# A change to a kernel

A Trainium2 kernel in Tile for eight cores. Each change is traced through the code before it is run; then its result is given, and at the end why.

## The inputs

From the reference program:

~~~python
kernel_name = 'mk_adj_preln_d4_adj_256_f066d0'
~~~

The reference program's inputs, by name, type and shape, before any split over the cores:

~~~text
x: bfloat16 [128, 64, 256]
adj: bfloat16 [64, 64]
L0_gnn_Wg0: bfloat16 [256, 256]
L0_gnn_bg0: bfloat16 [256]
L0_gnn_Wg1: bfloat16 [256, 256]
L0_gnn_bg1: bfloat16 [256]
L0_gnn_Wih: bfloat16 [4, 1024, 256]
L0_gnn_Whh: bfloat16 [4, 1024, 256]
L0_gnn_bih: bfloat16 [4, 1024]
L0_gnn_bhh: bfloat16 [4, 1024]
L1_gnn_W1: bfloat16 [512, 256]
L1_gnn_b1: bfloat16 [512]
L1_gnn_g1: bfloat16 [512]
L1_gnn_be1: bfloat16 [512]
L1_gnn_W2: bfloat16 [256, 512]
L1_gnn_b2: bfloat16 [256]
L1_gnn_g2: bfloat16 [256]
L1_gnn_be2: bfloat16 [256]
L2_gnn_W: bfloat16 [3, 256, 256]
L2_gnn_bias: bfloat16 [256]
L3_gnn_Wqkv: bfloat16 [256, 768]
L3_gnn_Wo: bfloat16 [256, 256]
~~~

## The kernel

This version passes the check below.

~~~python
from concourse import bass, mybir
from concourse.masks import make_identity
AX = ("core_a", "core_b", "hbm")
F32 = mybir.dt.float32
BF = mybir.dt.bfloat16
ACT = mybir.ActivationFunctionType
ALU = mybir.AluOpType
GROUPS = [list(range(8))]
T = 64
NT = 8
EPS = 1e-5
BIG = 1e30
def input_shard_spec():
    return {
        "x": (AX, None, None),
        "L0_gnn_Wih": (None, AX, None),
        "L0_gnn_Whh": (None, AX, None),
    }
def kernel(tc, ins, outs):
    nc = tc.nc
    PE, DVE, SC, PO = nc.tensor, nc.vector, nc.scalar, nc.gpsimd
    out = outs[0]
    with (
        tc.sbuf_pool(name="const", bufs=1) as cp,
        tc.sbuf_pool(name="work", bufs=1) as wp,
        tc.sbuf_pool(name="rot", bufs=4) as rp,
        tc.psum_pool(name="ps", bufs=8) as pp,
    ):
        def bank(name="bank"):
            return pp.tile([128, 512], F32, name=name, tag="bank")
        def bankb(name="bankb"):
            return pp.tile([128, 1024], BF, name=name, tag="bank")
        SC.preload_act_table_set("natural_log_exp_and_others")
        xb = wp.tile([128, NT, 256], BF, name="xb")
        xsrc = ins["x"][:, :, :].rearrange("(n two) t d -> (two t) n d", two=2)
        wnat = wp.tile([128, 2, 4, 256], BF, name="wnat")
        nc.sync.dma_start(out=xb[:, 0:2], in_=xsrc[:, 0:2])
        nc.scalar.dma_start(out=wnat[:, 0, 0:2], in_=ins["L0_gnn_Wih"][0:2].rearrange("p g k -> g p k"))
        nc.sync.dma_start(out=wnat[:, 1, 1:2], in_=ins["L0_gnn_Whh"][1:2].rearrange("p g k -> g p k"))
        abd = cp.tile([128, 128], BF, name="abd")
        DVE.memset(abd[:], 0.0)
        nc.scalar.dma_start(out=abd[0:64, 0:64], in_=ins["adj"][:, :])
        nc.scalar.dma_start(out=abd[64:128, 64:128], in_=ins["adj"][:, :])
        def load(name, shape, src, eng=None):
            t = cp.tile(shape, BF, name=name)
            (eng or nc.sync).dma_start(out=t[:], in_=src)
            return t
        nc.sync.dma_start(out=xb[:, 2:8], in_=xsrc[:, 2:8])
        wg0 = load("wg0", [128, 2, 256], ins["L0_gnn_Wg0"][:, :].rearrange("(k p) o -> p k o", p=128))
        bg0 = load("bg0", [1, 256], ins["L0_gnn_bg0"][:].unsqueeze(0))
        nc.sync.dma_start(out=wnat[:, 0, 2:4], in_=ins["L0_gnn_Wih"][2:4].rearrange("p g k -> g p k"))
        nc.sync.dma_start(out=wnat[:, 1, 2:4], in_=ins["L0_gnn_Whh"][2:4].rearrange("p g k -> g p k"))
        wg1 = load("wg1", [128, 2, 256], ins["L0_gnn_Wg1"][:, :].rearrange("(k p) o -> p k o", p=128))
        bg1 = load("bg1", [1, 256], ins["L0_gnn_bg1"][:].unsqueeze(0))
        bihn = load("bihn", [32, 128], ins["L0_gnn_bih"][:, :].rearrange("p (c f) -> (p c) f", f=128))
        bhhn = load("bhhn", [32, 128], ins["L0_gnn_bhh"][:, :].rearrange("p (c f) -> (p c) f", f=128))
        idf = cp.tile([128, 128], F32, name="idf")
        make_identity(nc, idf[:])
        idb = cp.tile([128, 128], BF, name="idb")
        DVE.tensor_copy(idb[:], idf[:])
        ones = cp.tile([128, 128], BF, name="ones")
        DVE.memset(ones[:], 1.0)
        epst = cp.tile([128, 1], F32, name="epst")
        DVE.memset(epst[:], EPS)
        adjT = cp.tile([128, 128], BF, name="adjT")
        pt = bankb()
        PE.transpose(pt[:, 0:128], abd[:], idb[:])
        DVE.tensor_copy(adjT[:], pt[:, 0:128])
        rs = cp.tile([1, 4, 128], BF, name="rs")
        pr = bank()
        PE.matmul(pr[0:1, 0:128], ones[:, 0:1], adjT[:], start=True, stop=True)
        for i in range(4):
            DVE.tensor_copy(rs[0:1, i], pr[0:1, 0:128])
        wmine = [wp.tile([128, 768], BF, name="wm0"), wp.tile([128, 1024], BF, name="wm1")]
        wall = [wp.tile([128, 8, 768], BF, name="wall0", tag="big0", padded_shape=[128, 8, 1024]), wp.tile([128, 8, 1024], BF, name="wall1", tag="big1")]
        wcol = {}
        col = 0
        for p in (0, 1):
            for m in (0, 1):
                if p == 0 and m == 1:
                    continue
                for kh in range(2):
                    wcol[p, m, kh] = (0, col)
                    col += 128
        col = 0
        for p in (2, 3):
            for m in (0, 1):
                for kh in range(2):
                    wcol[p, m, kh] = (1, col)
                    col += 128
        def share(ti, evac):
            items = [(k, v[1]) for k, v in wcol.items() if v[0] == ti]
            ps = bankb()
            for (p, m, kh), c in items:
                PE.transpose(ps[:, c : c + 128], wnat[:, m, p, kh * 128 : (kh + 1) * 128], idb[:])
            n = 128 * len(items)
            evac(wmine[ti][:], ps[:, 0:n])
            with tc.collective(replica_groups=GROUPS, shared_outs=[wall[ti][:]], sems=1) as cc:
                (recv,) = cc.sems
                cc.remote_dma_broadcast_einops(wall[ti][:], wmine[ti][:], remote_sem=recv, repeat="R p f -> S p R f")
                cc.wait_inc(recv, 16, acquire=[wall[ti][:]])
        with tc.high_priority():
            share(0, SC.copy)
            share(1, SC.copy)
        def late(name, shape, src):
            t = cp.tile(shape, BF, name=name)
            flat = t[:] if len(shape) == 2 else t[:].rearrange({3: "p a b -> p (a b)", 4: "p a b c -> p (a b c)"}[len(shape)])
            PO.tensor_copy(flat[0:1, 0:1], wall[1][0:1, 0, 0:1])
            nc.sync.dma_start(out=t[:], in_=src)
            return t
        w1n = late("w1n", [128, 4, 256], ins["L1_gnn_W1"][:, :].rearrange("(c p) d -> p c d", p=128))
        w2n = late("w2n", [128, 2, 512], ins["L1_gnn_W2"][:, :].rearrange("(c p) d -> p c d", p=128))
        wqkv = late("wqkv", [128, 2, 768], ins["L3_gnn_Wqkv"][:, :].rearrange("(c p) d -> p c d", p=128))
        won = late("won", [128, 2, 256], ins["L3_gnn_Wo"][:, :].rearrange("(c p) d -> p c d", p=128))
        wl2 = late("wl2", [128, 3, 2, 256], ins["L2_gnn_W"][:, :, :].rearrange("k (c p) d -> p k c d", p=128))
        b2r = cp.tile([1, 256], BF, name="b2r")
        nc.sync.dma_start(out=b2r[:], in_=ins["L2_gnn_bias"][:].unsqueeze(0))
        gbn = cp.tile([12, 128], BF, name="gbn")
        nc.sync.dma_start(out=gbn[0:4], in_=ins["L1_gnn_g1"][:].rearrange("(c f) -> c f", f=128))
        nc.sync.dma_start(out=gbn[4:8], in_=ins["L1_gnn_be1"][:].rearrange("(c f) -> c f", f=128))
        nc.sync.dma_start(out=gbn[8:10], in_=ins["L1_gnn_g2"][:].rearrange("(c f) -> c f", f=128))
        nc.sync.dma_start(out=gbn[10:12], in_=ins["L1_gnn_be2"][:].rearrange("(c f) -> c f", f=128))
        def wT(p, m, blk, kh):
            ti, c = wcol[p, m, kh]
            return wall[ti][:, blk, c : c + 128]
        bsum = cp.tile([32, 128], F32, name="bsum")
        DVE.tensor_add(bsum[:], bihn[:], bhhn[:])
        bias = cp.tile([128, 32], F32, name="bias")
        pb = bank()
        PE.transpose(pb[:, 0:32], bsum[:], idf[0:32, 0:32])
        DVE.tensor_copy(bias[:], pb[:, 0:32])
        def ln_stats(xin):
            st = rp.tile([128, 2, 6], F32, name="lnst")
            mv = rp.tile([128, 2, 2], F32, name="lnmv")
            for j in range(2):
                DVE.bn_stats(st[:, j], xin[:, j])
                DVE.bn_aggr(mv[:, j], st[:, j])
            rstd = rp.tile([128, 2], F32, name="lnr")
            SC.activation(rstd[:], mv[:, :, 1], ACT.Ln, bias=epst[:])
            SC.activation(rstd[:], rstd[:], ACT.Exp, scale=-0.5)
            return mv, rstd
        def ln_center(xs, mv, dst):
            for j in range(2):
                DVE.tensor_scalar(dst[:, j], xs[:, j], mv[:, j, 0:1], 0.0, ALU.subtract, ALU.max)
        def scaled(mat, rstd, width, eng):
            outm = rp.tile([128, 2, width], BF, name="scm", tag=f"scm{width}")
            for j in range(2):
                eng.tensor_scalar_mul(outm[:, j], mat, rstd[:, j : j + 1])
            return outm
        def run(gens, skew):
            live, todo, r = [], list(gens), 0
            while todo or live:
                if todo and r % skew == 0:
                    live.append(todo.pop(0))
                for gen in list(live):
                    try:
                        next(gen)
                    except StopIteration:
                        live.remove(gen)
                r += 1
        X0 = wp.tile([128, 2, 1024], BF, name="X0")
        def agg(src, rhs, evac):
            ps = bank()
            for fh in range(2):
                for j in range(2):
                    PE.matmul(ps[:, fh * 256 + j * 128 : fh * 256 + (j + 1) * 128], src[:, j, fh * 128 : (fh + 1) * 128], rhs(j), start=True, stop=True)
            dst = rp.tile([128, 2, 256], BF, name="agd", tag="agd")
            evac(dst[:].rearrange("p a b -> p (a b)"), ps[:])
            return dst
        def gnn(u):
            xs = xb[:, 2 * u : 2 * u + 2]
            mv, rstd = ln_stats(xs)
            yield
            hn = rp.tile([128, 2, 256], BF, name="hn")
            ln_center(xs, mv, hn)
            ar = scaled(adjT[:], rstd, 128, PO)
            yield
            a1 = agg(hn, lambda j: ar[:, j], DVE.tensor_copy)
            yield
            ps = bank()
            for j in range(2):
                o = ps[:, j * 256 : (j + 1) * 256]
                for kh in range(2):
                    PE.matmul(o, a1[:, kh, j * 128 : (j + 1) * 128], wg0[:, kh], start=(kh == 0), stop=False)
                PE.matmul(o, rs[0:1, 0], bg0[0:1], start=False, stop=True)
            h1 = rp.tile([128, 2, 256], BF, name="h1")
            SC.activation(h1[:].rearrange("p a b -> p (a b)"), ps[:], ACT.Relu)
            yield
            a2 = agg(h1, lambda j: adjT[:], DVE.tensor_copy)
            yield
            ps = bank()
            for oh in range(2):
                o = ps[:, oh * 256 : (oh + 1) * 256]
                for kh in range(2):
                    PE.matmul(o, wg1[:, kh, oh * 128 : (oh + 1) * 128], a2[:, kh], start=(kh == 0), stop=False)
                PE.matmul(o, bg1[0:1, oh * 128 : (oh + 1) * 128], rs[0:1, 0:2].rearrange("p a b -> p (a b)"), start=False, stop=True)
            SC.activation(X0[:, :, u * 256 : (u + 1) * 256], ps[:].rearrange("p (a b) -> p a b", a=2), ACT.Relu)
            yield
        run([gnn(u) for u in range(4)], 2)
        An = cp.tile([128, 128], F32, name="An")
        DVE.tensor_add(An[:], abd[:], idf[:])
        AnT = cp.tile([128, 128], F32, name="AnT")
        DVE.tensor_add(AnT[:], adjT[:], idf[:])
        deg = cp.tile([128, 4], F32, name="deg")
        DVE.reduce_sum(deg[:, 0:1], An[:], axis=mybir.AxisListType.X)
        DVE.reduce_sum(deg[:, 1:2], AnT[:], axis=mybir.AxisListType.X)
        dg = cp.tile([128, 128], F32, name="dg")
        DVE.tensor_mul(dg[:], An[:], idf[:])
        DVE.reduce_sum(deg[:, 2:3], dg[:], axis=mybir.AxisListType.X)
        DVE.tensor_add(deg[:, 3:4], deg[:, 0:1], deg[:, 1:2])
        DVE.tensor_sub(deg[:, 3:4], deg[:, 3:4], deg[:, 2:3])
        dinv = cp.tile([128, 1], F32, name="dinv")
        SC.activation(dinv[:], deg[:, 3:4], ACT.Ln)
        SC.activation(dinv[:], dinv[:], ACT.Exp, scale=-0.5)
        DVE.tensor_scalar_mul(dg[:], idf[:], dinv[:])
        ps = bank()
        PE.matmul(ps[:, 0:128], An[:], dg[:], start=True, stop=True)
        AhT = cp.tile([128, 128], BF, name="AhT")
        DVE.tensor_scalar_mul(AhT[:], ps[:, 0:128], dinv[:])
        amask = cp.tile([128, 3, 128], BF, name="amask")
        DVE.tensor_mul(amask[:, 0], adjT[:], idb[:])
        PO.affine_select(out=amask[:, 1], in_=adjT[:], compare_op=ALU.is_gt, fill=0.0, base=0, pattern=[[-1, 128]], channel_multiplier=1)
        PO.affine_select(out=amask[:, 2], in_=adjT[:], compare_op=ALU.is_gt, fill=0.0, base=0, pattern=[[1, 128]], channel_multiplier=-1)
        nmask = cp.tile([128, 128], BF, name="nmask")
        DVE.tensor_scalar_mul(nmask[:], abd[:], -1.0)
        DVE.memset(nmask[64:128, 0:64], BIG)
        PO.affine_select(out=nmask[:], in_=nmask[:], compare_op=ALU.is_ge, fill=BIG, base=0, pattern=[[-1, 128]], channel_multiplier=1)
        H = wp.tile([128, 2, 16, T], BF, name="H")
        GI, GF, GG, GO = 0, 1, 2, 3
        last_tanh = [None]
        def lstm_step(p, s, b0, b1, xview, hprev, cst, hout):
            nw = T // p
            nb = b1 - b0
            N = nb * nw
            gates = [GI, GG, GF, GO] if s else [GI, GG, GO]
            act = {}
            for ga in gates:
                gt = rp.tile([128, 2, N], BF, name=f"g{ga}_{p}", tag=f"g{ga}", bufs=2, padded_shape=[128, 2, 512])
                act[ga] = gt
                per = 2 if 2 * N <= 512 else 1
                for h0_ in range(0, 2, per):
                    ps = bank()
                    first = True
                    todo = []
                    for m, rhs in ((0, xview), (1, hprev)):
                        if rhs is None:
                            continue
                        for hh in range(per):
                            for kh in range(2):
                                todo.append((m, hh, kh, rhs))
                    for i, (m, hh, kh, rhs) in enumerate(todo):
                        blk = ga * 2 + h0_ + hh
                        PE.matmul(
                            ps[:, hh * N : (hh + 1) * N], wT(p - 1, m, blk, kh), rhs(kh),
                            start=(i == 0), stop=(i == len(todo) - 1), skip_group_check=True,
                        )
                    for hh in range(per):
                        blk = ga * 2 + h0_ + hh
                        SC.activation(
                            gt[:, h0_ + hh], ps[:, hh * N : (hh + 1) * N],
                            ACT.Tanh if ga == GG else ACT.Sigmoid,
                            bias=bias[:, (p - 1) * 8 + blk : (p - 1) * 8 + blk + 1],
                        )
            c = rp.tile([128, 2, N], BF, name=f"c_{p}", tag="c", bufs=4, padded_shape=[128, 2, 512])
            if s:
                t1 = rp.tile([128, 2, N], BF, name=f"t1_{p}", tag="t1", bufs=2, padded_shape=[128, 2, 512])
                DVE.tensor_mul(t1[:], act[GI][:], act[GG][:])
                t2 = rp.tile([128, 2, N], BF, name=f"t2_{p}", tag="t2", bufs=2, padded_shape=[128, 2, 512])
                DVE.tensor_mul(t2[:], act[GF][:], cst[:])
                DVE.tensor_add(c[:], t1[:], t2[:])
            else:
                DVE.tensor_mul(c[:], act[GI][:], act[GG][:])
            th = rp.tile([128, 2, N], BF, name=f"th_{p}", tag="th", bufs=2, padded_shape=[128, 2, 512])
            last_tanh[0] = SC.activation(th[:], c[:], ACT.Tanh)
            hout(act[GO], th)
            return c
        def lstm(p, groups):
            nw = T // p
            state = [None] * len(groups)
            hp = [None] * len(groups)
            for s in range(p):
                for gi, (b0, b1) in enumerate(groups):
                    nb = b1 - b0
                    N = nb * nw
                    if p == 1:
                        def xview(kh, b0=b0, b1=b1):
                            return X0[:, kh, b0 * T : b1 * T]
                    else:
                        def xview(kh, b0=b0, b1=b1):
                            return H[:, kh, b0:b1, s : s + p * (nw - 1) + 1 : p]
                    hv = None
                    if s:
                        def hv(kh, t=hp[gi]):
                            return t[:, kh]
                    if s == p - 1:
                        def hout(o, th, b0=b0, b1=b1, nb=nb):
                            for kh in range(2):
                                dst = H[:, kh, b0:b1, p - 1 : p - 1 + p * (nw - 1) + 1 : p]
                                DVE.tensor_mul(
                                    dst, o[:, kh].rearrange("q (b w) -> q b w", b=nb),
                                    th[:, kh].rearrange("q (b w) -> q b w", b=nb),
                                )
                    else:
                        ht = rp.tile([128, 2, N], BF, name=f"h_{p}", tag="h", bufs=4, padded_shape=[128, 2, 256])
                        def hout(o, th, ht=ht):
                            DVE.tensor_mul(ht[:], o[:], th[:])
                    state[gi] = lstm_step(p, s, b0, b1, xview, hv, state[gi], hout)
                    if s < p - 1:
                        hp[gi] = ht
        two = [(0, 8), (8, 16)]
        lstm(1, two)
        lstm(2, two)
        w1T = cp.tile([128, 2, 512], BF, name="w1T")
        for dk in range(2):
            ps = bankb()
            for c in range(4):
                PE.transpose(ps[:, c * 128 : (c + 1) * 128], w1n[:, c, dk * 128 : (dk + 1) * 128], idb[:])
            DVE.tensor_copy(w1T[:, dk], ps[:, 0:512])
        w2T = cp.tile([128, 4, 256], BF, name="w2T")
        ps = bankb()
        for hk in range(4):
            for c in range(2):
                PE.transpose(ps[:, hk * 256 + c * 128 : hk * 256 + (c + 1) * 128], w2n[:, c, hk * 128 : (hk + 1) * 128], idb[:])
        DVE.tensor_copy(w2T[:].rearrange("p a b -> p (a b)"), ps[:])
        gb = cp.tile([128, 12], F32, name="gb")
        psb = bankb()
        PE.transpose(psb[:, 0:12], gbn[:], idb[0:12, 0:12])
        DVE.tensor_copy(gb[:], psb[:, 0:12])
        lstm(3, two)
        wqkT = cp.tile([128, 3, 2, 256], BF, name="wqkT")
        for m in range(3):
            ps = bankb()
            for ck in range(2):
                for ih in range(2):
                    PE.transpose(ps[:, ck * 256 + ih * 128 : ck * 256 + (ih + 1) * 128], wqkv[:, ih, m * 256 + ck * 128 : m * 256 + (ck + 1) * 128], idb[:])
            DVE.tensor_copy(wqkT[:, m].rearrange("p a b -> p (a b)"), ps[:, 0:512])
        Mneg = cp.tile([128, 2, 256], BF, name="Mneg")
        Wvo = cp.tile([128, 2, 256], BF, name="Wvo")
        ps = bank()
        for ih in range(2):
            for ck in range(2):
                PE.matmul(ps[:, ih * 256 : (ih + 1) * 256], wqkT[:, 0, ck, ih * 128 : (ih + 1) * 128], wqkT[:, 1, ck], start=(ck == 0), stop=(ck == 1))
        DVE.tensor_scalar_mul(Mneg[:].rearrange("p a b -> p (a b)"), ps[:], -1.0 / 16.0)
        ps = bank()
        for ih in range(2):
            for ck in range(2):
                PE.matmul(ps[:, ih * 256 : (ih + 1) * 256], wqkT[:, 2, ck, ih * 128 : (ih + 1) * 128], won[:, ck], start=(ck == 0), stop=(ck == 1))
        DVE.tensor_copy(Wvo[:].rearrange("p a b -> p (a b)"), ps[:])
        lstm(4, two)
        with tc.issue_after(last_tanh[0].ins):
            SC.preload_act_table_set("natural_log_exp_and_others")
        Hf = H[:].rearrange("p k b t -> p k (b t)")
        x1b = wp.tile([128, NT, 256], BF, name="x1b")
        ag = wp.tile([128, 2, 1024], BF, name="ag")
        z1 = wp.tile([128, 4, 1024], BF, name="z1")
        st1 = wp.tile([128, 4, 2, 6], F32, name="st1")
        def flat(t):
            return t.rearrange("p a b -> p (a b)")
        def tok_residual(xs, feat, u):
            ps = bank()
            PE.matmul(ps[:], idb[:], flat(xs), start=True, stop=False, skip_group_check=True)
            n = 0
            for j in range(2):
                tt = 2 * u + j
                for kh in range(2):
                    n += 1
                    PE.matmul(ps[:, j * 256 + kh * 128 : j * 256 + (kh + 1) * 128], feat(kh, tt), idb[:], start=False, stop=(n == 4), skip_group_check=True)
            return ps
        def l1(u):
            ps = tok_residual(xb[:, 2 * u : 2 * u + 2], lambda kh, tt: Hf[:, kh, tt * 128 : (tt + 1) * 128], u)
            xs = x1b[:, 2 * u : 2 * u + 2]
            SC.activation(flat(xs), ps[:], ACT.Copy)
            mv, rstd = ln_stats(ps[:].rearrange("p (a b) -> p a b", a=2))
            yield
            hn = rp.tile([128, 2, 256], BF, name="hn")
            ln_center(xs, mv, hn)
            ar = scaled(AhT[:], rstd, 128, PO)
            yield
            ps = bank()
            for fh in range(2):
                for j in range(2):
                    PE.matmul(ps[:, fh * 256 + j * 128 : fh * 256 + (j + 1) * 128], hn[:, j, fh * 128 : (fh + 1) * 128], ar[:, j], start=True, stop=True)
            (DVE.tensor_copy if u % 2 else SC.copy)(ag[:, :, u * 256 : (u + 1) * 256], ps[:].rearrange("p (a b) -> p a b", a=2))
            yield
            if u % 2:
                g = u // 2
                for c in range(4):
                    ps = bank()
                    for dk in range(2):
                        PE.matmul(ps[:], w1T[:, dk, c * 128 : (c + 1) * 128], ag[:, dk, g * 512 : (g + 1) * 512], start=(dk == 0), stop=(dk == 1))
                    DVE.bn_stats(st1[:, c, g], ps[:])
                    SC.activation(z1[:, c, g * 512 : (g + 1) * 512], ps[:], ACT.Copy)
                    yield
        run([l1(u) for u in range(4)], 1)
        def bn_exchange(st, nblk, goff, name):
            mine = wp.tile([128, nblk, 3], F32, name=f"mine{name}")
            PO.memset(mine[:], 1.0)
            for c in range(nblk):
                DVE.bn_aggr(mine[:, c, 1:3], flat(st[:, c]))
            ev = wp.tile([128, 8, nblk * 3], F32, name=f"ev{name}")
            with tc.collective(replica_groups=GROUPS, shared_outs=[ev[:]], sems=1) as cc:
                (recv,) = cc.sems
                cc.remote_dma_broadcast_einops(ev[:], flat(mine[:]), remote_sem=recv, repeat="R p f -> S p R f")
                cc.wait_inc(recv, 16, acquire=[ev[:]])
            gm = wp.tile([128, nblk, 2], F32, name=f"gm{name}")
            for c in range(nblk):
                DVE.bn_aggr(gm[:, c], ev[:, :, c * 3 : c * 3 + 3])
            r = wp.tile([128, nblk], F32, name=f"rs{name}")
            SC.activation(r[:], gm[:, :, 1], ACT.Ln, bias=epst[:])
            SC.activation(r[:], r[:], ACT.Exp, scale=-0.5)
            s = wp.tile([128, nblk], F32, name=f"sc{name}")
            nsh = wp.tile([128, nblk], F32, name=f"ns{name}")
            sh = wp.tile([128, nblk], F32, name=f"sh{name}")
            DVE.tensor_mul(s[:], r[:], gb[:, goff : goff + nblk])
            DVE.tensor_mul(nsh[:], gm[:, :, 0], s[:])
            DVE.tensor_sub(sh[:], gb[:, goff + nblk : goff + 2 * nblk], nsh[:])
            DVE.tensor_sub(nsh[:], nsh[:], gb[:, goff + nblk : goff + 2 * nblk])
            return s, sh, nsh
        s1, sh1, nsh1 = bn_exchange(st1, 4, 0, "a")
        z2ps = []
        st2 = wp.tile([128, 2, 2, 6], F32, name="st2")
        for g in range(2):
            gs = slice(g * 512, (g + 1) * 512)
            for c in range(4):
                if c == 3:
                    SC.activation(z1[:, c, gs], z1[:, c, gs], ACT.Relu, bias=sh1[:, c : c + 1], scale=s1[:, c : c + 1])
                else:
                    DVE.tensor_scalar(z1[:, c, gs], z1[:, c, gs], s1[:, c : c + 1], nsh1[:, c : c + 1], ALU.mult, ALU.max)
            for o in range(2):
                ps = bank()
                for c in range(4):
                    PE.matmul(ps[:], w2T[:, c, o * 128 : (o + 1) * 128], z1[:, c, gs], start=(c == 0), stop=(c == 3))
                DVE.bn_stats(st2[:, o, g], ps[:])
                z2ps.append((o, g, ps))
        s2, sh2, _ = bn_exchange(st2, 2, 8, "b")
        z2 = wp.tile([128, 2, 1024], BF, name="z2")
        for o, g, ps in z2ps:
            dst = z2[:, o, g * 512 : (g + 1) * 512]
            if o:
                SC.activation(dst, ps[:], ACT.Identity, bias=sh2[:, o : o + 1], scale=s2[:, o : o + 1])
            else:
                DVE.tensor_scalar(dst, ps[:], s2[:, o : o + 1], sh2[:, o : o + 1], ALU.mult, ALU.add)
        ob = [wp.tile([128, 4, 256], BF, name=f"ob{g}") for g in range(2)]
        every = [wp.tile([128, 8, 4 * 256], BF, name=f"every{g}", tag=f"big{g}") for g in range(2)]
        osrc = out[:, :, :].rearrange("(r n two) t d -> (two t) r n d", two=2, r=8)
        am = flat(amask[:])
        def tail(u):
            ps = tok_residual(x1b[:, 2 * u : 2 * u + 2], lambda kh, tt: z2[:, kh, tt * 128 : (tt + 1) * 128], u)
            x2 = rp.tile([128, 2, 256], BF, name="x2")
            SC.activation(flat(x2[:]), ps[:], ACT.Copy)
            mv, rstd = ln_stats(ps[:].rearrange("p (a b) -> p a b", a=2))
            yield
            hn = rp.tile([128, 2, 256], BF, name="hn")
            ln_center(x2, mv, hn)
            ar = scaled(am, rstd, 384, PO)
            yield
            gk = rp.tile([128, 2, 2, 384], BF, name="gk", bufs=2)
            for j in range(2):
                for fh in range(2):
                    ps = bank()
                    PE.matmul(ps[:, 0:384], hn[:, j, fh * 128 : (fh + 1) * 128], ar[:, j], start=True, stop=True)
                    (DVE.tensor_copy if fh else SC.copy)(gk[:, j, fh], ps[:, 0:384])
            yield
            ps = bank()
            PE.matmul(ps[:], idb[:], flat(x2[:]), start=True, stop=False, skip_group_check=True)
            for j in range(2):
                o = ps[:, j * 256 : (j + 1) * 256]
                for k in range(3):
                    for fh in range(2):
                        PE.matmul(o, gk[:, j, fh, k * 128 : (k + 1) * 128], wl2[:, k, fh], start=False, stop=False, skip_group_check=True)
                PE.matmul(o, ones[0:1, :], b2r[:], start=False, stop=(j == 1), skip_group_check=True)
            x3 = rp.tile([128, 2, 256], BF, name="x3")
            SC.activation(flat(x3[:]), ps[:], ACT.Copy)
            mv, rstd = ln_stats(ps[:].rearrange("p (a b) -> p a b", a=2))
            yield
            hn = rp.tile([128, 2, 256], BF, name="hn")
            ln_center(x3, mv, hn)
            dr = scaled(idb[:], rstd, 128, PO)
            yield
            ps = bank()
            for fh in range(2):
                for j in range(2):
                    PE.matmul(ps[:, fh * 256 + j * 128 : fh * 256 + (j + 1) * 128], hn[:, j, fh * 128 : (fh + 1) * 128], dr[:, j], start=True, stop=True)
            hT = rp.tile([128, 2, 256], BF, name="hT")
            SC.copy(flat(hT[:]), ps[:])
            yield
            ps = bank()
            for oh in range(2):
                for kh in range(2):
                    PE.matmul(ps[:, oh * 256 : (oh + 1) * 256], Mneg[:, kh, oh * 128 : (oh + 1) * 128], hT[:, kh], start=(kh == 0), stop=(kh == 1))
            gT = rp.tile([128, 2, 256], BF, name="gT")
            DVE.tensor_copy(flat(gT[:]), ps[:])
            ps = bank()
            for j in range(2):
                for kh in range(2):
                    PE.matmul(ps[:, j * 256 : (j + 1) * 256], hT[:, kh, j * 128 : (j + 1) * 128], Wvo[:, kh], start=(kh == 0), stop=(kh == 1))
            V = rp.tile([128, 2, 256], BF, name="V")
            SC.copy(flat(V[:]), ps[:])
            yield
            ps = bank()
            for j in range(2):
                o = ps[:, j * 128 : (j + 1) * 128]
                for kh in range(2):
                    PE.matmul(o, gT[:, kh, j * 128 : (j + 1) * 128], hT[:, kh, j * 128 : (j + 1) * 128], start=(kh == 0), stop=False)
                PE.matmul(o, idb[:], nmask[:], start=False, stop=True)
            nmax = rp.tile([128, 2], F32, name="nmax")
            DVE.tensor_reduce(nmax[:], ps[:, 0:256].rearrange("p (a b) -> p a b", a=2), axis=mybir.AxisListType.X, op=ALU.min)
            pe = rp.tile([128, 2, 128], BF, name="pexp")
            rsum = rp.tile([128, 2], F32, name="rsum")
            for j in range(2):
                SC.activation(pe[:, j], ps[:, j * 128 : (j + 1) * 128], ACT.Exp, bias=nmax[:, j : j + 1], scale=-1.0, accum_out=rsum[:, j : j + 1])
            rinv = rp.tile([128, 2], F32, name="rinv")
            DVE.reciprocal(rinv[:], rsum[:])
            yield
            ps = bankb()
            for j in range(2):
                PE.transpose(ps[:, j * 128 : (j + 1) * 128], pe[:, j], idb[:])
            peT = rp.tile([128, 2, 128], BF, name="peT")
            DVE.tensor_copy(flat(peT[:]), ps[:, 0:256])
            yield
            ps = bank()
            for j in range(2):
                PE.matmul(ps[:, j * 256 : (j + 1) * 256], peT[:, j], V[:, j], start=True, stop=True)
            g, jj = u // 2, (u % 2) * 2
            for j in range(2):
                DVE.scalar_tensor_tensor(ob[g][:, jj + j], ps[:, j * 256 : (j + 1) * 256], rinv[:, j : j + 1], x3[:, j], ALU.mult, ALU.add)
            if u % 2:
                with tc.collective(replica_groups=GROUPS, shared_outs=[every[g][:]], sems=1) as cc:
                    (recv,) = cc.sems
                    cc.remote_dma_broadcast_einops(every[g][:], flat(ob[g][:]), remote_sem=recv, repeat="R p f -> S p R f")
                    cc.wait_inc(recv, 16, acquire=[every[g][:]])
                for r in range(8):
                    nc.sync.dma_start(out=osrc[:, r, g * 4 : g * 4 + 4], in_=every[g][:, r].rearrange("p (n d) -> p n d", n=4))
            yield
        run([tail(u) for u in range(4)], 3)
~~~

## The check

Each version is built for the chip and then run in the instruction-level simulator with its race detector on. The run must end, and the outputs must be finite and agree with the reference within bounds. A version can fail by a data race, a semaphore race, a deadlock, NaN or inf, wrong values, a read of memory that it has not written, or a refusal by the build. The simulator fills memory that was never written with NaN and refuses most reads of bytes that still belong to an earlier tile. Tile gives a tile its slot at its first write; tiles of one tag take their slots in the order in which the code first writes them, while other ready work may be reordered; a deadlock over slots is found when the kernel is built. The race detector takes semaphore waits and drains, with what follows from them, as order. Queue order serves between TensorE's matmuls and transposes, except in the row-tile case below; on another engine it does not order a compute instruction's write after an earlier compute instruction's read, whatever the distance. It also counts as data races, when nothing orders them, two engines on one PSUM bank and 32-partition quadrant, reads included; two matmuls from different row tiles of one tiling mode into one bank and quadrant; and two Pool instructions in which different Q7 cores both read or both write the same 16 partitions, the cores being counted from each operand's start partition. A wait on an engine's compute instruction covers its earlier compute instructions. Most reads of SBUF or PSUM bytes last written under another tensor's name are refused, padding included.

## Change 1, to the kernel above

~~~diff
--- before.py
+++ after.py
@@ -30,13 +30,18 @@
             return pp.tile([128, 512], F32, name=name, tag="bank")
         def bankb(name="bankb"):
             return pp.tile([128, 1024], BF, name=name, tag="bank")
+        ENG = mybir.EngineType
+        startup = tc.manual_schedule(engines={ENG.PE, ENG.Activation, ENG.DVE, ENG.SP})
+        startup.__enter__()
         SC.preload_act_table_set("natural_log_exp_and_others")
         xb = wp.tile([128, NT, 256], BF, name="xb")
         xsrc = ins["x"][:, :, :].rearrange("(n two) t d -> (two t) n d", two=2)
         wnat = wp.tile([128, 2, 4, 256], BF, name="wnat")
+        nc.sync.dma_start(out=wnat[:, 0, 0:2], in_=ins["L0_gnn_Wih"][0:2].rearrange("p g k -> g p k"))
         nc.sync.dma_start(out=xb[:, 0:2], in_=xsrc[:, 0:2])
-        nc.scalar.dma_start(out=wnat[:, 0, 0:2], in_=ins["L0_gnn_Wih"][0:2].rearrange("p g k -> g p k"))
         nc.sync.dma_start(out=wnat[:, 1, 1:2], in_=ins["L0_gnn_Whh"][1:2].rearrange("p g k -> g p k"))
+        warm = wp.tile([128, 512], BF, name="warm")
+        DVE.memset(warm[:], 0.0)
         abd = cp.tile([128, 128], BF, name="abd")
         DVE.memset(abd[:], 0.0)
         nc.scalar.dma_start(out=abd[0:64, 0:64], in_=ins["adj"][:, :])
@@ -45,13 +50,16 @@
             t = cp.tile(shape, BF, name=name)
             (eng or nc.sync).dma_start(out=t[:], in_=src)
             return t
-        nc.sync.dma_start(out=xb[:, 2:8], in_=xsrc[:, 2:8])
+        nc.sync.dma_start(out=xb[:, 2:4], in_=xsrc[:, 2:4])
         wg0 = load("wg0", [128, 2, 256], ins["L0_gnn_Wg0"][:, :].rearrange("(k p) o -> p k o", p=128))
-        bg0 = load("bg0", [1, 256], ins["L0_gnn_bg0"][:].unsqueeze(0))
+        bg0 = cp.tile([1, 2, 256], BF, name="bg0")
+        for i in range(2):
+            nc.sync.dma_start(out=bg0[:, i], in_=ins["L0_gnn_bg0"][:].unsqueeze(0))
+        nc.sync.dma_start(out=xb[:, 4:8], in_=xsrc[:, 4:8])
+        wg1 = load("wg1", [128, 2, 256], ins["L0_gnn_Wg1"][:, :].rearrange("(k p) o -> p k o", p=128))
+        bg1 = load("bg1", [1, 256], ins["L0_gnn_bg1"][:].unsqueeze(0))
         nc.sync.dma_start(out=wnat[:, 0, 2:4], in_=ins["L0_gnn_Wih"][2:4].rearrange("p g k -> g p k"))
         nc.sync.dma_start(out=wnat[:, 1, 2:4], in_=ins["L0_gnn_Whh"][2:4].rearrange("p g k -> g p k"))
-        wg1 = load("wg1", [128, 2, 256], ins["L0_gnn_Wg1"][:, :].rearrange("(k p) o -> p k o", p=128))
-        bg1 = load("bg1", [1, 256], ins["L0_gnn_bg1"][:].unsqueeze(0))
         bihn = load("bihn", [32, 128], ins["L0_gnn_bih"][:, :].rearrange("p (c f) -> (p c) f", f=128))
         bhhn = load("bhhn", [32, 128], ins["L0_gnn_bhh"][:, :].rearrange("p (c f) -> (p c) f", f=128))
         idf = cp.tile([128, 128], F32, name="idf")
@@ -62,46 +70,112 @@
         DVE.memset(ones[:], 1.0)
         epst = cp.tile([128, 1], F32, name="epst")
         DVE.memset(epst[:], EPS)
-        adjT = cp.tile([128, 128], BF, name="adjT")
-        pt = bankb()
-        PE.transpose(pt[:, 0:128], abd[:], idb[:])
-        DVE.tensor_copy(adjT[:], pt[:, 0:128])
-        rs = cp.tile([1, 4, 128], BF, name="rs")
-        pr = bank()
-        PE.matmul(pr[0:1, 0:128], ones[:, 0:1], adjT[:], start=True, stop=True)
-        for i in range(4):
-            DVE.tensor_copy(rs[0:1, i], pr[0:1, 0:128])
+        ps = bank()
+        for _ in range(10):
+            PE.matmul(ps[:], warm[:, 0:128], warm[:], start=True, stop=True)
         wmine = [wp.tile([128, 768], BF, name="wm0"), wp.tile([128, 1024], BF, name="wm1")]
         wall = [wp.tile([128, 8, 768], BF, name="wall0", tag="big0", padded_shape=[128, 8, 1024]), wp.tile([128, 8, 1024], BF, name="wall1", tag="big1")]
         wcol = {}
-        col = 0
-        for p in (0, 1):
-            for m in (0, 1):
-                if p == 0 and m == 1:
-                    continue
-                for kh in range(2):
-                    wcol[p, m, kh] = (0, col)
-                    col += 128
-        col = 0
-        for p in (2, 3):
-            for m in (0, 1):
-                for kh in range(2):
-                    wcol[p, m, kh] = (1, col)
-                    col += 128
-        def share(ti, evac):
+        for ti, keys in ((0, ((0, 0), (1, 0), (1, 1))), (1, ((2, 0), (2, 1), (3, 0), (3, 1)))):
+            for i, (p, m) in enumerate(keys):
+                for kh in range(2):
+                    wcol[p, m, kh] = (ti, (2 * i + kh) * 128)
+        def share(ti):
             items = [(k, v[1]) for k, v in wcol.items() if v[0] == ti]
             ps = bankb()
             for (p, m, kh), c in items:
                 PE.transpose(ps[:, c : c + 128], wnat[:, m, p, kh * 128 : (kh + 1) * 128], idb[:])
             n = 128 * len(items)
-            evac(wmine[ti][:], ps[:, 0:n])
+            SC.copy(wmine[ti][:], ps[:, 0:n])
             with tc.collective(replica_groups=GROUPS, shared_outs=[wall[ti][:]], sems=1) as cc:
                 (recv,) = cc.sems
                 cc.remote_dma_broadcast_einops(wall[ti][:], wmine[ti][:], remote_sem=recv, repeat="R p f -> S p R f")
                 cc.wait_inc(recv, 16, acquire=[wall[ti][:]])
-        with tc.high_priority():
-            share(0, SC.copy)
-            share(1, SC.copy)
+        share(0)
+        adjT = cp.tile([128, 128], BF, name="adjT")
+        pt = bankb()
+        PE.transpose(pt[:, 0:128], abd[:], idb[:])
+        rs = cp.tile([1, 2, 128], BF, name="rs")
+        pr = bank()
+        def adj_prep():
+            DVE.tensor_copy(adjT[:], pt[:, 0:128])
+            PE.matmul(pr[0:1, 0:128], ones[:, 0:1], adjT[:], start=True, stop=True)
+            for i in range(2):
+                DVE.tensor_copy(rs[0:1, i], pr[0:1, 0:128])
+        def ln_stats(xin):
+            st = rp.tile([128, 2, 6], F32, name="lnst")
+            mv = rp.tile([128, 2, 2], F32, name="lnmv")
+            for j in range(2):
+                DVE.bn_stats(st[:, j], xin[:, j])
+                DVE.bn_aggr(mv[:, j], st[:, j])
+            rstd = rp.tile([128, 2], F32, name="lnr")
+            SC.activation(rstd[:], mv[:, :, 1], ACT.Ln, bias=epst[:])
+            SC.activation(rstd[:], rstd[:], ACT.Exp, scale=-0.5)
+            return mv, rstd
+        def ln_center(xs, mv, dst):
+            for j in range(2):
+                DVE.tensor_scalar(dst[:, j], xs[:, j], mv[:, j, 0:1], 0.0, ALU.subtract, ALU.max)
+        def scaled(mat, rstd, width, eng):
+            outm = rp.tile([128, 2, width], BF, name="scm", tag=f"scm{width}")
+            for j in range(2):
+                eng.tensor_scalar_mul(outm[:, j], mat, rstd[:, j : j + 1])
+            return outm
+        def run(gens, skew):
+            live, todo, r = [], list(gens), 0
+            while todo or live:
+                if todo and r % skew == 0:
+                    live.append(todo.pop(0))
+                for gen in list(live):
+                    try:
+                        next(gen)
+                    except StopIteration:
+                        live.remove(gen)
+                r += 1
+        X0 = wp.tile([128, 2, 1024], BF, name="X0")
+        def agg(src, rhs, evac):
+            ps = bank()
+            for fh in range(2):
+                for j in range(2):
+                    PE.matmul(ps[:, fh * 256 + j * 128 : fh * 256 + (j + 1) * 128], src[:, j, fh * 128 : (fh + 1) * 128], rhs(j), start=True, stop=True)
+            dst = rp.tile([128, 2, 256], BF, name="agd", tag="agd")
+            evac(dst[:].rearrange("p a b -> p (a b)"), ps[:])
+            return dst
+        def gnn(u):
+            xs = xb[:, 2 * u : 2 * u + 2]
+            mv, rstd = ln_stats(xs)
+            yield
+            hn = rp.tile([128, 2, 256], BF, name="hn")
+            ln_center(xs, mv, hn)
+            if u == 0:
+                adj_prep()
+            ar = scaled(adjT[:], rstd, 128, DVE)
+            yield
+            if u == 1:
+                share(1)
+            a1 = agg(hn, lambda j: ar[:, j], DVE.tensor_copy)
+            yield
+            ps = bank()
+            for j in range(2):
+                o = ps[:, j * 256 : (j + 1) * 256]
+                for kh in range(2):
+                    PE.matmul(o, a1[:, kh, j * 128 : (j + 1) * 128], wg0[:, kh], start=(j == 0 and kh == 0), stop=False, skip_group_check=True)
+            PE.matmul(ps[:], rs[0:1, 0], bg0[0:1].rearrange("p a b -> p (a b)"), start=False, stop=True, skip_group_check=True)
+            h1 = rp.tile([128, 2, 256], BF, name="h1")
+            SC.activation(h1[:].rearrange("p a b -> p (a b)"), ps[:], ACT.Relu)
+            yield
+            a2 = agg(h1, lambda j: adjT[:], DVE.tensor_copy)
+            yield
+            ps = bank()
+            for oh in range(2):
+                o = ps[:, oh * 256 : (oh + 1) * 256]
+                for kh in range(2):
+                    PE.matmul(o, wg1[:, kh, oh * 128 : (oh + 1) * 128], a2[:, kh], start=(kh == 0), stop=False)
+                PE.matmul(o, bg1[0:1, oh * 128 : (oh + 1) * 128], rs[0:1, 0:2].rearrange("p a b -> p (a b)"), start=False, stop=True)
+            SC.activation(X0[:, :, u * 256 : (u + 1) * 256], ps[:].rearrange("p (a b) -> p a b", a=2), ACT.Relu)
+            yield
+        run([gnn(u) for u in range(4)], 1)
+        SC.preload_act_table_set("sigmoid_and_others")
+        startup.__exit__(None, None, None)
         def late(name, shape, src):
             t = cp.tile(shape, BF, name=name)
             flat = t[:] if len(shape) == 2 else t[:].rearrange({3: "p a b -> p (a b)", 4: "p a b c -> p (a b c)"}[len(shape)])
@@ -129,102 +203,6 @@
         pb = bank()
         PE.transpose(pb[:, 0:32], bsum[:], idf[0:32, 0:32])
         DVE.tensor_copy(bias[:], pb[:, 0:32])
-        def ln_stats(xin):
-            st = rp.tile([128, 2, 6], F32, name="lnst")
-            mv = rp.tile([128, 2, 2], F32, name="lnmv")
-            for j in range(2):
-                DVE.bn_stats(st[:, j], xin[:, j])
-                DVE.bn_aggr(mv[:, j], st[:, j])
-            rstd = rp.tile([128, 2], F32, name="lnr")
-            SC.activation(rstd[:], mv[:, :, 1], ACT.Ln, bias=epst[:])
-            SC.activation(rstd[:], rstd[:], ACT.Exp, scale=-0.5)
-            return mv, rstd
-        def ln_center(xs, mv, dst):
-            for j in range(2):
-                DVE.tensor_scalar(dst[:, j], xs[:, j], mv[:, j, 0:1], 0.0, ALU.subtract, ALU.max)
-        def scaled(mat, rstd, width, eng):
-            outm = rp.tile([128, 2, width], BF, name="scm", tag=f"scm{width}")
-            for j in range(2):
-                eng.tensor_scalar_mul(outm[:, j], mat, rstd[:, j : j + 1])
-            return outm
-        def run(gens, skew):
-            live, todo, r = [], list(gens), 0
-            while todo or live:
-                if todo and r % skew == 0:
-                    live.append(todo.pop(0))
-                for gen in list(live):
-                    try:
-                        next(gen)
-                    except StopIteration:
-                        live.remove(gen)
-                r += 1
-        X0 = wp.tile([128, 2, 1024], BF, name="X0")
-        def agg(src, rhs, evac):
-            ps = bank()
-            for fh in range(2):
-                for j in range(2):
-                    PE.matmul(ps[:, fh * 256 + j * 128 : fh * 256 + (j + 1) * 128], src[:, j, fh * 128 : (fh + 1) * 128], rhs(j), start=True, stop=True)
-            dst = rp.tile([128, 2, 256], BF, name="agd", tag="agd")
-            evac(dst[:].rearrange("p a b -> p (a b)"), ps[:])
-            return dst
-        def gnn(u):
-            xs = xb[:, 2 * u : 2 * u + 2]
-            mv, rstd = ln_stats(xs)
-            yield
-            hn = rp.tile([128, 2, 256], BF, name="hn")
-            ln_center(xs, mv, hn)
-            ar = scaled(adjT[:], rstd, 128, PO)
-            yield
-            a1 = agg(hn, lambda j: ar[:, j], DVE.tensor_copy)
-            yield
-            ps = bank()
-            for j in range(2):
-                o = ps[:, j * 256 : (j + 1) * 256]
-                for kh in range(2):
-                    PE.matmul(o, a1[:, kh, j * 128 : (j + 1) * 128], wg0[:, kh], start=(kh == 0), stop=False)
-                PE.matmul(o, rs[0:1, 0], bg0[0:1], start=False, stop=True)
-            h1 = rp.tile([128, 2, 256], BF, name="h1")
-            SC.activation(h1[:].rearrange("p a b -> p (a b)"), ps[:], ACT.Relu)
-            yield
-            a2 = agg(h1, lambda j: adjT[:], DVE.tensor_copy)
-            yield
-            ps = bank()
-            for oh in range(2):
-                o = ps[:, oh * 256 : (oh + 1) * 256]
-                for kh in range(2):
-                    PE.matmul(o, wg1[:, kh, oh * 128 : (oh + 1) * 128], a2[:, kh], start=(kh == 0), stop=False)
-                PE.matmul(o, bg1[0:1, oh * 128 : (oh + 1) * 128], rs[0:1, 0:2].rearrange("p a b -> p (a b)"), start=False, stop=True)
-            SC.activation(X0[:, :, u * 256 : (u + 1) * 256], ps[:].rearrange("p (a b) -> p a b", a=2), ACT.Relu)
-            yield
-        run([gnn(u) for u in range(4)], 2)
-        An = cp.tile([128, 128], F32, name="An")
-        DVE.tensor_add(An[:], abd[:], idf[:])
-        AnT = cp.tile([128, 128], F32, name="AnT")
-        DVE.tensor_add(AnT[:], adjT[:], idf[:])
-        deg = cp.tile([128, 4], F32, name="deg")
-        DVE.reduce_sum(deg[:, 0:1], An[:], axis=mybir.AxisListType.X)
-        DVE.reduce_sum(deg[:, 1:2], AnT[:], axis=mybir.AxisListType.X)
-        dg = cp.tile([128, 128], F32, name="dg")
-        DVE.tensor_mul(dg[:], An[:], idf[:])
-        DVE.reduce_sum(deg[:, 2:3], dg[:], axis=mybir.AxisListType.X)
-        DVE.tensor_add(deg[:, 3:4], deg[:, 0:1], deg[:, 1:2])
-        DVE.tensor_sub(deg[:, 3:4], deg[:, 3:4], deg[:, 2:3])
-        dinv = cp.tile([128, 1], F32, name="dinv")
-        SC.activation(dinv[:], deg[:, 3:4], ACT.Ln)
-        SC.activation(dinv[:], dinv[:], ACT.Exp, scale=-0.5)
-        DVE.tensor_scalar_mul(dg[:], idf[:], dinv[:])
-        ps = bank()
-        PE.matmul(ps[:, 0:128], An[:], dg[:], start=True, stop=True)
-        AhT = cp.tile([128, 128], BF, name="AhT")
-        DVE.tensor_scalar_mul(AhT[:], ps[:, 0:128], dinv[:])
-        amask = cp.tile([128, 3, 128], BF, name="amask")
-        DVE.tensor_mul(amask[:, 0], adjT[:], idb[:])
-        PO.affine_select(out=amask[:, 1], in_=adjT[:], compare_op=ALU.is_gt, fill=0.0, base=0, pattern=[[-1, 128]], channel_multiplier=1)
-        PO.affine_select(out=amask[:, 2], in_=adjT[:], compare_op=ALU.is_gt, fill=0.0, base=0, pattern=[[1, 128]], channel_multiplier=-1)
-        nmask = cp.tile([128, 128], BF, name="nmask")
-        DVE.tensor_scalar_mul(nmask[:], abd[:], -1.0)
-        DVE.memset(nmask[64:128, 0:64], BIG)
-        PO.affine_select(out=nmask[:], in_=nmask[:], compare_op=ALU.is_ge, fill=BIG, base=0, pattern=[[-1, 128]], channel_multiplier=1)
         H = wp.tile([128, 2, 16, T], BF, name="H")
         GI, GF, GG, GO = 0, 1, 2, 3
         last_tanh = [None]
@@ -310,6 +288,33 @@
         two = [(0, 8), (8, 16)]
         lstm(1, two)
         lstm(2, two)
+        An = cp.tile([128, 128], F32, name="An")
+        DVE.tensor_add(An[:], abd[:], idf[:])
+        AnT = cp.tile([128, 128], F32, name="AnT")
+        DVE.tensor_add(AnT[:], adjT[:], idf[:])
+        deg = cp.tile([128, 4], F32, name="deg")
+        DVE.reduce_sum(deg[:, 0:1], An[:], axis=mybir.AxisListType.X)
+        DVE.reduce_sum(deg[:, 1:2], AnT[:], axis=mybir.AxisListType.X)
+        dg = cp.tile([128, 128], F32, name="dg")
+        DVE.tensor_mul(dg[:], An[:], idf[:])
+        DVE.reduce_sum(deg[:, 2:3], dg[:], axis=mybir.AxisListType.X)
+        DVE.tensor_add(deg[:, 3:4], deg[:, 0:1], deg[:, 1:2])
+        DVE.tensor_sub(deg[:, 3:4], deg[:, 3:4], deg[:, 2:3])
+        dinv = cp.tile([128, 1], F32, name="dinv")
+        PO.tensor_scalar(dinv[:], deg[:, 3:4], -0.5, None, ALU.pow)
+        DVE.tensor_scalar_mul(dg[:], idf[:], dinv[:])
+        ps = bank()
+        PE.matmul(ps[:, 0:128], An[:], dg[:], start=True, stop=True)
+        AhT = cp.tile([128, 128], BF, name="AhT")
+        DVE.tensor_scalar_mul(AhT[:], ps[:, 0:128], dinv[:])
+        amask = cp.tile([128, 3, 128], BF, name="amask")
+        DVE.tensor_mul(amask[:, 0], adjT[:], idb[:])
+        PO.affine_select(out=amask[:, 1], in_=adjT[:], compare_op=ALU.is_gt, fill=0.0, base=0, pattern=[[-1, 128]], channel_multiplier=1)
+        PO.affine_select(out=amask[:, 2], in_=adjT[:], compare_op=ALU.is_gt, fill=0.0, base=0, pattern=[[1, 128]], channel_multiplier=-1)
+        nmask = cp.tile([128, 128], BF, name="nmask")
+        DVE.tensor_scalar_mul(nmask[:], abd[:], -1.0)
+        DVE.memset(nmask[64:128, 0:64], BIG)
+        PO.affine_select(out=nmask[:], in_=nmask[:], compare_op=ALU.is_ge, fill=BIG, base=0, pattern=[[-1, 128]], channel_multiplier=1)
         w1T = cp.tile([128, 2, 512], BF, name="w1T")
         for dk in range(2):
             ps = bankb()
@@ -370,11 +375,11 @@
             ps = tok_residual(xb[:, 2 * u : 2 * u + 2], lambda kh, tt: Hf[:, kh, tt * 128 : (tt + 1) * 128], u)
             xs = x1b[:, 2 * u : 2 * u + 2]
             SC.activation(flat(xs), ps[:], ACT.Copy)
-            mv, rstd = ln_stats(ps[:].rearrange("p (a b) -> p a b", a=2))
+            mv, rstd = ln_stats(xs)
             yield
             hn = rp.tile([128, 2, 256], BF, name="hn")
             ln_center(xs, mv, hn)
-            ar = scaled(AhT[:], rstd, 128, PO)
+            ar = scaled(AhT[:], rstd, 128, DVE)
             yield
             ps = bank()
             for fh in range(2):
@@ -448,11 +453,11 @@
             ps = tok_residual(x1b[:, 2 * u : 2 * u + 2], lambda kh, tt: z2[:, kh, tt * 128 : (tt + 1) * 128], u)
             x2 = rp.tile([128, 2, 256], BF, name="x2")
             SC.activation(flat(x2[:]), ps[:], ACT.Copy)
-            mv, rstd = ln_stats(ps[:].rearrange("p (a b) -> p a b", a=2))
+            mv, rstd = ln_stats(x2)
             yield
             hn = rp.tile([128, 2, 256], BF, name="hn")
             ln_center(x2, mv, hn)
-            ar = scaled(am, rstd, 384, PO)
+            ar = scaled(am, rstd, 384, DVE)
             yield
             gk = rp.tile([128, 2, 2, 384], BF, name="gk", bufs=2)
             for j in range(2):
@@ -471,11 +476,11 @@
                 PE.matmul(o, ones[0:1, :], b2r[:], start=False, stop=(j == 1), skip_group_check=True)
             x3 = rp.tile([128, 2, 256], BF, name="x3")
             SC.activation(flat(x3[:]), ps[:], ACT.Copy)
-            mv, rstd = ln_stats(ps[:].rearrange("p (a b) -> p a b", a=2))
+            mv, rstd = ln_stats(x3)
             yield
             hn = rp.tile([128, 2, 256], BF, name="hn")
             ln_center(x3, mv, hn)
-            dr = scaled(idb[:], rstd, 128, PO)
+            dr = scaled(idb[:], rstd, 128, DVE)
             yield
             ps = bank()
             for fh in range(2):
@@ -532,4 +537,4 @@
                 for r in range(8):
                     nc.sync.dma_start(out=osrc[:, r, g * 4 : g * 4 + 4], in_=every[g][:, r].rearrange("p (n d) -> p n d", n=4))
             yield
-        run([tail(u) for u in range(4)], 3)
+        run([tail(u) for u in range(4)], 1)
~~~

### Trace

1. The hunks in order.
 - `startup = tc.manual_schedule(engines={ENG.PE, ENG.Activation, ENG.DVE, ENG.SP})` opens before the first loads. The Wih load moves from the ACT queue to SP, and a `warm` tile [128,512] bf16 is added.
 - `xb` is loaded as 0:2, 2:4, 4:8. `bg0` becomes [1,2,256], filled by two DMAs. wg1 and bg1 load earlier.
 - Ten warm matmuls go into one `bank` tile. `wcol` is rewritten, `share` loses its evac argument and `high_priority`, `rs` shrinks to [1,2,128], and `adj_prep` is split off.
 - The GNN helpers move up, `scaled` goes to DVE, `share(1)` moves inside `gnn(1)`, one bias matmul covers 512 columns, and the skew is 1. A sigmoid table preload follows, then the schedule closes.
 - The `An` to `nmask` block moves after `lstm(2, two)`, with `dinv` by Pool `ALU.pow`.
 - l1 and tail: `ln_stats` reads the bf16 SBUF copy, `scaled` runs on DVE, and the tail skew goes from 3 to 1.

2. Loads. Do the three pieces of `xb` cover it? 0:2 + 2:4 + 4:8 = 8 blocks, and units 0 to 3 read 2u:2u+2. In `wnat`, `[:, 1, 0:1]` is never loaded. Is it read? `keys` has (0,0), (1,0), (1,1), (2,0), (2,1), (3,0), (3,1). The missing (p=0, m=1) is never transposed, and `lstm(1)` passes `hv = None`, so `wT(0, 1, ...)` is not called. Both `bg0` halves are written by `bg0[:, i]`, i = 0, 1. `warm` is wholly memset before its matmuls. No unwritten byte is found here.

3. `wcol`. With `(2 * i + kh) * 128`, ti=0 gives (0,0) at 0, 128, (1,0) at 256, 384, and (1,1) at 512, 640, which totals 768. For ti=1 the eight pieces run 0 to 896, total 1024. Both fit `wm0`/`wm1` and the 1024-column `bankb`. The columns equal the old ones.

4. In-order schedule. Could an engine wait on something behind itself?
 - SP has only loads into fresh tiles.
 - ACT: preload, two `abd` DMAs (waiting on `DVE.memset(abd)`), then `SC.copy(wmine[0])` (waiting on PE), then Ln/Exp.
 - DVE: memsets, then `DVE.tensor_copy(idb, idf)` behind Pool's identity, then `ones`, `epst`, then the GNN.
 - PE: warm matmuls, share(0) transposes, the `pt` transpose, then `pr`.
 Every producer is earlier in the text, so data edges all point backwards. At r=1, DVE does `adjT`, PE does `pr`, then DVE does the `rs` copies; none reads a later line. What remains are the slots.

5. PSUM slots in the startup, 8 of tag `bank`, by first write: warm 1, share(0) 2, `pt` 3, `pr` 4, gnn0 agg 5 (r=2), gnn0 wg0 6 (r=3), share(1) 7, gnn1 agg 8, then gnn0's second agg (r=4) takes the warm slot. Warm has no reader and ended long before. The next, gnn1's wg0 at r=4, takes share(0)'s, read by the early `SC.copy`. `pt` is read at r=1 and `pr` at r=1. `pr = bank()` is called before use, but its slot comes at its first write, inside `adj_prep`. Each slot's last reader stands in the text before its next writer, so no cycle exists even in strict order.

6. SBUF slots in the startup. `agd` has 4 slots and 8 tiles: a1_0 (r=2), a1_1 (r=3), a2_0 and a1_2 (r=4), a2_1 and a1_3 (r=5), a2_2 (r=6), a2_3 (r=7). a2_1 needs a1_0, read at r=3; a1_3 needs a1_1, read at r=4; a2_2 needs a2_0, read by gnn0 at r=5; a2_3 needs a1_2, read at r=5. `hn`, `h1`, `lnst`, `lnmv`, `lnr` and `scm128` have one tile per unit in four slots. The rotation closes.

7. `adjT` before first read: `adj_prep()` runs at u==0 just before `scaled(adjT[:], ...)`. Units 1 to 3 reach theirs at r=2 or later. `rs[0:1, 0]` is first read at r=3, after both copies at r=1.

8. The wide bias matmul. `start=(j == 0 and kh == 0)` is one start for the bank. Does the second half start on stale sums? The Trainium skill's PSUM page states that a first matmul clears the bits of its whole 2 KiB bank on the quadrants written, and that a later matmul overwrites where the bit is clear. Here M=128 covers all quadrants, so j=1, kh=0 overwrites columns 256:512, and kh=1 adds. The last matmul has K=1, lhsT [1,128], rhs [1,512], and 512 fp32 outputs fill exactly one bank. It adds rs × bg0 to each half, the old sum. Values hold.

9. `share(1)` in unit 1, r=3. It needs `wnat[:, :, 2:4]`, loaded by SP with no dependence on PE. `wall[1]` is first read by `late`, after the schedule closes, and `acquire=[wall[ti][:]]` names that tile. Each core issues the two collectives in the same text order. How the collective's own instructions mix with a manual schedule is not in the printed lines.

10. Moved mask block. `abd`, `adjT`, `idf` and `idb` are const tiles with bufs=1, still live. `AhT` is first read in l1, `amask` and `nmask` in tail, all later. `PO.tensor_scalar(dinv[:], deg[:, 3:4], -0.5, None, ALU.pow)` has SBUF operands, so no PSUM rule touches Pool. `deg` is the same positive self-loop degree, and deg^-0.5 equals exp(-0.5 ln deg). Whether Pool takes `pow` the Trainium skill does not say; the operand shapes and dtypes are plain. This stays a small build risk.

11. Table sets. The ScalarE page lists tanh in the sigmoid set, and the LSTM uses Sigmoid and Tanh. With `dinv` on Pool, no Ln/Exp falls inside the LSTM. The later natural-log preload remains. No activation loses its function.

12. `ln_stats(xs)`, `ln_stats(x2)` and `ln_stats(x3)`. The bf16 copies are written by `SC.activation(..., ACT.Copy)` just before. Statistics now come from the rounded values that `ln_center` also reads, so only rounding of order 2^-9 is added per element, which averages out over 256. The PSUM tile now has only the ACT reader. Each `xin[:, j]` is [128,256].

13. Tail with skew 1. Is `gk` with `bufs=2` too few for four units?
 - gk0 is written r=2, read r=3; gk1 written r=3, read r=4. gk2 at r=4 needs gk0, already read. gk3 at r=5 needs gk1, read at r=4.
 - `hn` order: 0a (r1), 1a (r2), 2a (r3), 0b and 3a (r4), 1b (r5), 2b (r6), 3b (r7). 3a takes 0a's slot, read r=2; 1b takes 1a's, read r=3; 2b takes 2a's, read r=4; 3b takes 0b's, read r=5.
 - `lnmv` and `lnr`: 0a, 1a, 2a, then 0b and 3a at r=3; 3a needs 0a, read r=1. The rest follow the same pattern.
 - `x2`, `x3`, `hT`, `gT`, `V`, `pexp` and `scm384` have one tile per unit in four slots.
 - Each PSUM tile is written and drained within one stage, and the `z2ps` banks are drained before the tail.
 No slot cycle.

14. `scaled` on DVE: `amask` flat [128,384], `rstd[:, j:j+1]` fp32 [P,1], all starting at partition 0, so the quadrant hazard does not arise. Two new DVE writes into a reused `scm` slot follow PE reads, which Tile orders by semaphore.

15. Space. Per partition about 79,600 (work, warm included) + 31,000 (const) + 93,100 (rot) = 203,700 bytes against about 212,800. Growth is 1024 + 512 − 512 bytes. It fits with about 9 KB to spare.

16. Weighing. No certain fault was found. The riskiest new access is the single-start bank with the 512-column bias matmul, closed by `start=(j == 0 and kh == 0)` clearing the whole bank. The residual risks are collectives inside a manual schedule and Pool `pow`, neither decided by printed lines. The forecast is a pass.

Verdict before the run: it passes the check (chance of passing: 82 in 100).

### Result

The version was refused by the build.

~~~text
AssertionError: tensor_scalar on nc.gpsimd: op0=pow and op1=bypass must each be one of bypass, add, subtract, mult, max, min, is_equal, is_gt, is_ge, is_le, is_lt, the Pool engine's TENSOR_SCALAR op set (neuron-cc: NCC_IXCG966 "Instruction engine check failed (Pool)"; a bit-vector op pair is a Vector-engine-only form there, NCC_IBIR766). not_equal and the bit-vector ops run on nc.vector.tensor_scalar; divide, pow, mod and abs_max on neither engine's tensor_scalar
~~~

## Trying a fix

The message refuses `op0=pow` in a `tensor_scalar` on `nc.gpsimd`; its op1, bypass, is in the allowed set. Change 1 brings this in with `PO.tensor_scalar(dinv[:], deg[:, 3:4], -0.5, None, ALU.pow)`, which step 10 left as a small build risk. The message also says that pow runs on neither engine's `tensor_scalar`, so moving the line to DVE cannot cure it. The repair must supply deg^-0.5 from supported operations. The kernel before the change did so as exp(-0.5 ln deg), with two `SC.activation` calls. Restoring just those two at the block's new place keeps the block after `lstm(2, two)`. The other printed `tensor_scalar` calls with named ops run on DVE and use subtract, max, mult and add; no other `ALU.pow` is printed.

~~~diff
--- before.py
+++ after.py
@@ -302,5 +302,6 @@
         DVE.tensor_sub(deg[:, 3:4], deg[:, 3:4], deg[:, 2:3])
         dinv = cp.tile([128, 1], F32, name="dinv")
-        PO.tensor_scalar(dinv[:], deg[:, 3:4], -0.5, None, ALU.pow)
+        SC.activation(dinv[:], deg[:, 3:4], ACT.Ln)
+        SC.activation(dinv[:], dinv[:], ACT.Exp, scale=-0.5)
         DVE.tensor_scalar_mul(dg[:], idf[:], dinv[:])
         ps = bank()
~~~

Both activations stood in the passing version with the same operands, and no pow remains. They add no tile and no byte of space. Ln and Exp now fall between LSTM passes, so table loads must be placed around them, as the passing version already needed for its mixed functions. The refusal may have hidden a scheduling, slot or race fault, chiefly in the manual schedule with its two collectives. That unseen part is the main risk. Chance of passing: 80 in 100.

The patched version passed the check.

The pass confirms that exp(-0.5 ln deg) in place of `ALU.pow` clears the refusal and that no fault was hidden behind it in the check; the patched version was not run on a chip. The patch cures the fault. It gives up one aim of the change, which was to have no Ln or Exp between the LSTM passes. Computing `deg` and `dinv` before the preload of `sigmoid_and_others` would be another place; no run tested that.

## Why change 1 failed

The rule comes from the build: an operation outside Pool's `tensor_scalar` set is refused whatever the operands' shapes, dtypes and memory. Before the change the power was formed on ScalarE as an `ACT.Ln` followed by an `ACT.Exp` with `scale=-0.5`, so no ALU operation had to supply it.

On a chip. The build refuses this version, so no program exists and nothing reaches a chip.

The trace in hindsight. Step 10 met the line, noted that "the operand shapes and dtypes are plain", and called it "a small build risk". Plain shapes say nothing about whether the engine has the operation. The diff showed the signs: this is the only `pow` in the kernel, it is a new Pool instruction, and it replaces a working Ln/Exp pair. The refusal turned on the engine's operation set, and an open question about it deserved far more weight in step 16.

Step 11 builds on the same line: "With `dinv` on Pool, no Ln/Exp falls inside the LSTM". In the patched version the pair stands between `lstm(2, two)` and `lstm(3, two)`.

Step 13 holds. With skew 1, unit u's first `hn` is made at round u+1 and its second at u+4, so 0b and 3a fall together at r=4, and each `gk` is read one round after it is written. The patched version keeps those lines.

To carry over. When a change brings in a new ALU operation, or moves one to another engine, check that this engine's form of the instruction accepts that operation; plain operand shapes do not show it. By the message, `pow` runs on the `tensor_scalar` of neither Pool nor the Vector engine.
